# A change to a kernel

A Trainium2 kernel in raw Bass. Each change is traced through the code before it is run; then its result is given, and at the end why.

## The inputs

The reference program's inputs, by name, type and shape:

~~~text
L0_attn_x: float32 [4, 2048, 256]
L0_attn_in_proj_w: float32 [1024, 256]
L0_attn_conv_w: float32 [512, 1, 4]
L0_attn_conv_b: float32 [512]
L0_attn_x_proj_w: float32 [96, 512]
L0_attn_dt_proj_w: float32 [512, 64]
L0_attn_dt_proj_b: float32 [512]
L0_attn_A_log: float32 [512, 16]
L0_attn_out_proj_w: float32 [256, 512]
L0_ffn_Wg_DN: float32 [256, 8]
L0_ffn_Wl1_ND2H: float32 [8, 256, 1024]
L0_ffn_Wl2_NHD: float32 [8, 512, 256]
L0_c: float32 [4, 256]
L0_wmod: float32 [256, 1536]
~~~

## The kernel

This version passes the check below. Parts that the changes do not touch are left out, as marked.

~~~python
from contextlib import ExitStack
import concourse.bass as bass
from concourse import mybir
F32 = mybir.dt.float32
I32 = mybir.dt.int32
ALU = mybir.AluOpType
ACT = mybir.ActivationFunctionType
AX_X = mybir.AxisListType.X
P = 128
BATCH, SEQ, D = 4, 2048, 256
DI, DT_RANK, STATE, KCONV = 512, 64, 16, 4
NEXP, H = 8, 512
NR = NEXP - 1
T = 512
NCHUNK = BATCH * SEQ // T
CPB = SEQ // T
TT = T // P
KD = D // P
KI = DI // P
DS = 32
NSET = DI // DS
NF = P // DS
NG = STATE // NF
SPC = P // DS
RING = 8
# ... lines 26 to 29 left out
NTILE = BATCH * SEQ // P
SLOT_TILES = NTILE + NR - 1
DT_ROWS = DT_RANK + 1
PROJ = DT_ROWS + 2 * STATE
SHARED_SETS = (2, 5, 7, 10, 13, 15)
UBUF = 3
OWN_SETS = tuple(s for s in range(NSET) if s not in SHARED_SETS)
EMPTY = 1 << 20
# ... lines 38 to 158 stand in the diff
        sem = lambda n: ctx.enter_context(nc.semaphore(n))
        sb = lambda n, s: ctx.enter_context(nc.sbuf_tensor(n, s, F32))
        ps = lambda n, s: ctx.enter_context(nc.psum_tensor(n, s, F32))
        xin = sb("xin", [P, TT, D])
        hT = xin[:].rearrange("p t d -> p (t d)").rearrange("p (k t) -> p k t", k=KD)
        stats, mv = sb("stats", [P, TT, 6]), sb("mv", [P, TT, 2])
        var, mean, rstd, shift = (sb(n, [P, TT]) for n in ("var", "mean", "rstd", "shift"))
        xpad, us, res = t["xpad"], sb("us", [P, 2, KI, T]), sb("res", [P, 2, KI, T])
        xdbl = sb("xdbl", [PROJ, T])
        delta, xres = sb("delta", [P, KI, T]), sb("xres", [P, TT, D])
        d_rep, u_rep = sb("d_rep", [P, 2, KI, T]), sb("u_rep", [P, UBUF, T])
# ... lines 170 to 177 stand in the diff
        xdbl_made, dt_made, db_made, out_made = sem("xdbl_made"), sem("dt_made"), sem("db_made"), sem("out_made")
        halo_ready = sem("halo_ready")
        xs_ready, us_pre, us_ready, res_pre, res_ready = sem("xs_ready"), sem("us_pre"), sem("us_ready"), sem("res_pre"), sem("res_ready")
        xdbl_ready, bc_kept, bc_loaded = sem("xdbl_ready"), sem("bc_kept"), sem("bc_loaded")
        abs_ready, exp_ready, log_ready, delta_ready, du_ready = sem("abs_ready"), sem("exp_ready"), sem("log_ready"), sem("delta_ready"), sem("du_ready")
# ... lines 183 to 188 left out
        block = ctx.enter_context(nc.Block())
# ... lines 190 to 208 left out
        known = lambda c: isinstance(c, int)
# ... lines 210 to 225 left out
        before = holders()
# ... lines 227 to 244 left out
        def _(sp):
            def load_x(f):
                sp.dma_start(xin[:], x_in[f]).then_inc(x_loaded, 16)
            def load_w_out(b):
                sp.dma_start(t["w_out"][:], wout_dram[b]).then_inc(wout_loaded, 16)
# ... lines 250 to 268 left out
            def spread_u(c, i, par):
                q, j = divmod(SHARED_SETS[i], KI)
                hold(sp, du_ready, c + 1, held)
                if not (known(c) and c == 0 and i < UBUF):
                    hold(sp, dbu_shared, N_SHARED * c + i - UBUF + 1, held)
                for nf in range(NF):
                    sp.dma_start(u_rep[DS * nf:DS * nf + DS, i % UBUF], us[DS * q:DS * q + DS, par, j, :]).then_inc(urep_loaded[i % UBUF], 16)
            def body(c, m):
# ... lines 277 to 292 left out
                spread_u(c, UBUF + 1, par)
# ... lines 294 to 296 left out
                    load_x(c + 2)
                spread_u(c, UBUF + 2, par)
                if has_front(c):
# ... lines 300 to 312 stand in the diff
            sp.wait_ge(x1_ready, 2 * NCHUNK)
            sp.dma_start(x1_out[NCHUNK - 1], xres[:]).then_inc(x1_stored, 16)
            sp.wait_ge(x1_stored, 16 * NCHUNK)
        @block.tensor
        def _(pe):
# ... lines 318 to 324 left out
                        last = nc.tensor.transpose(ps_[:, tt * P:(tt + 1) * P], xin[:, tt, j * P:(j + 1) * P], t["ident"][:])
# ... lines 326 to 329 left out
                        last = nc.tensor.matmul(ps_[:, :], t["w_in"][:, k, col:col + P], hT[:, k, :], start=(k == 0), stop=(k == KD - 1))
# ... lines 331 to 333 left out
                        last = nc.tensor.matmul(ps_[:, :], t["w_conv"][:, j, k, :], xpad[:, j, k:k + T], start=(k == 0), stop=(k == KCONV - 1))
# ... lines 335 to 337 left out
                        last = nc.tensor.matmul(ps_[0:PROJ, :], t["w_x"][:, k, :], us[:, 1 - par, k, :], start=(k == 0), stop=(k == KI - 1))
                elif kind in ("DT", "DB"):
                    pe.wait_ge(xdbl_ready, f + 1)
                    last = nc.tensor.matmul(ps_[:, :], t["w_dt"][:, j * P:(j + 1) * P], xdbl[0:DT_ROWS, :], start=True, stop=True)
# ... lines 342 to 348 left out
                            last = nc.tensor.matmul(ps_[:, h * D:(h + 1) * D], res[:, 1 - par, k, tt * P:(tt + 1) * P], t["w_out"][:, k, :],
                                                    start=(k == 0), stop=(k == KI - 1))
                last.then_inc(made[kind], 1)
            def spread_u(c, s, par):
                i = OWN_SETS.index(s)
                q, j = divmod(s, KI)
                if i == 0:
                    pe.wait_ge(du_ready, c + 1)
                if not (known(c) and c == 0 and i < 2):
                    pe.wait_ge(dbu_own, N_OWN * c + i - 1)
                nc.tensor.matmul(u_ps[:, i % 2, :], t["spread"][DS * q:DS * q + DS].rearrange("p f d -> p (f d)"), us[DS * q:DS * q + DS, par, j, :],
                                 start=True, stop=True, tile_position=(DS * q, 0)).then_inc(u_made, 1)
# ... lines 361 to 366 left out
                        last = nc.tensor.matmul(y_ps[DS * q:DS * q + DS, :], t["gather"][:], hs[:, (SPC * j + q) % RING, g, :],
                                                start=(g == 0), stop=(g == NG - 1), skip_group_check=True,
                                                tile_position=(0, DS * q))
                last.then_inc(y_ready, 1)
            def body(c, m):
                par = m % 2
                for s in range(NSET):
                    if s + 2 in OWN_SETS:
                        spread_u(c, s + 2, par)
# ... lines 376 to 379 left out
                        sum_states(c - 1, KI - 1)
                    if s > SPC and s % SPC == SUM_AT:
# ... lines 382 to 393 stand in the diff
                group(g, NCHUNK, NCHUNK - 1, 0)
        @block.scalar
        def _(act):
            def halo(f, m):
                act.wait_ge(conv_made, KI * f)
                nc.scalar.activation(xpad[:, :, 0:KCONV - 1], t["none"][:] if m == 0 else xpad[:, :, T:T + KCONV - 1], ACT.Copy).then_inc(halo_ready, 1)
# ... lines 400 to 443 left out
            def silu_u(f, half):
                act.wait_ge(us_pre, KI * f + KI)
                nc.scalar.activation(us[:, half], us[:, half], ACT.Silu).then_inc(us_ready, 1)
                nc.scalar.preload_act_table_set("natural_log_exp_and_others")
# ... lines 448 to 456 left out
            def exps(c, s):
                q, j = divmod(s, KI)
                if j == 0:
                    act.wait_ge(drep_loaded[q % 2], 16 * NF * (2 * c + q // 2 + 1))
                for g in range(NG):
                    u = NG * s + g
                    if g == NG - 1:
                        if s:
                            save(c, s - 1)
                        elif has_back(c):
# ... lines 467 to 473 stand in the diff
            def save(c, s):
                act.wait_ge(scan_done, NG * (NSET * c + s + 1))
                nc.scalar.activation(state[:, NG * s:NG * s + NG], hs[:, s % RING, :, T - 1], ACT.Copy).then_inc(state_saved, 1)
            def body(c, m):
                for s in range(NSET):
                    exps(c, s)
                    for g in evict.get(s, []):
                        ahead = 2 if g in early and s >= EARLY else 1
                        if has_ahead(c) if ahead == 2 else has_front(c):
                            group(g, c + ahead, (m + ahead) % CPB)
                    if has_front(c):
                        if s == SILU_AT:
                            silu_u(c + 1, (m + 1) % 2)
# ... lines 487 to 489 left out
                            exp_delta(c + 1)
                        if s == LOG_AT:
# ... lines 492 to 501 stand in the diff
                    logs(0)
            silu_res(0, 0)
# ... lines 504 to 511 left out
        def _(dve):
# ... lines 513 to 523 left out
            def add_delta(f, j):
# ... lines 525 to 527 left out
                nc.vector.scalar_tensor_tensor(out=delta[:, j, :], in0=ps_[:, :], scalar=0.0, in1=delta[:, j, :],
                                               op0=ALU.max, op1=ALU.add).then_inc(delta_ready, 1)
            def states_in(c, s, par):
                i = OWN_SETS.index(s)
                dve.wait_ge(u_made, N_OWN * c + i + 1)
                if s % KI == 0 and not (known(c) and c == 0 and s < RING):
# ... lines 534 to 539 stand in the diff
                if s in OWN_SETS:
                    dve.wait_ge(dbu_own, N_OWN * c + OWN_SETS.index(s) + 1)
# ... lines 542 to 545 left out
                for g in range(NG):
                    u = NG * s + g
                    dve.wait_ge(da_ready, NG * NSET * c + u + 1)
                    nc.vector.tensor_tensor_scan(hs[:, s % RING, g, :], dA[:, u % ABANK, :], hs[:, s % RING, g, :], state[:, u:u + 1] if m else 0.0,
                                                 ALU.mult, ALU.add).then_inc(scan_done, 1)
# ... lines 551 to 561 left out
            def body(c, m):
                par = m % 2
                states_in(c, 0, par)
                for s in range(NSET):
# ... lines 566 to 578 left out
                        gate_y(c, s // SPC - 1, par)
                    if has_front(c):
# ... lines 581 to 588 stand in the diff
            residual(NCHUNK, 0)
            residual(NCHUNK, 1)
        @block.gpsimd
        def _(pool):
            def rsqrt(f):
                hold(pool, stats_ready, f + 1, held)
                nc.gpsimd.tensor_scalar(var[:], mv[:, :, 1], EPS, None, ALU.add).then_inc(rstd_step, 1)
                nc.gpsimd.tensor_scalar(mean[:], mv[:, :, 0], -1.0, None, ALU.mult).then_inc(rstd_step, 1)
                hold(pool, rstd_step, 3 * f + 2, held)
                nc.gpsimd.tensor_tensor(rstd[:], var[:], t["mhalf"][:, 0:TT], ALU.pow).then_inc(rstd_step, 1)
                hold(pool, rstd_step, 3 * f + 3, held)
                nc.gpsimd.tensor_tensor(shift[:], mean[:], rstd[:], ALU.mult).then_inc(shift_ready, 1)
            def weigh_u(f, half):
                hold(pool, delta_ready, KI * (f + 1), held)
                pool.wait_ge(us_ready, f + 1)
                pool.wait_ge(xdbl_made, f + 1)
# ... lines 605 to 610 stand in the diff
                if not (known(c) and c == 0 and s < RING):
                    pool.wait_ge(y_ready, SPC * c + (s - RING) // KI + 1)
                nc.gpsimd.tensor_tensor(hs[:, s % RING], u_rep[:, i % UBUF, :].unsqueeze(1).to_broadcast([P, NG, T]),
                                        b_rep[:, par, :].rearrange("p (g t) -> p g t", g=NG), ALU.mult).then_inc(dbu_shared, 1)
            def weigh_states(c, s, par):
                hold(pool, state_saved, NSET * c + s + 1, held)
                if s == 0:
                    pool.wait_ge(bc_loaded, 16 * 2 * NF * (c + 1))
                nc.gpsimd.tensor_tensor(hs[:, s % RING, :, :], hs[:, s % RING, :, :],
                                        c_rep[:, par, :].rearrange("p (g t) -> p g t", g=NG), ALU.mult).then_inc(hc_ready, 1)
            def body(c, m):
                par = m % 2
                for s in range(NSET):
                    weigh_states(c, s, par)
                    for n in SHARED_AT.get(s, ()):
                        if n > s:
                            states_in(c, n, par)
                        elif has_front(c):
                            states_in(c + 1, n, 1 - par)
                    if s == RSTD_AT and has_ahead(c):
# ... lines 631 to 645 stand in the diff
        sem = lambda n: ctx.enter_context(nc.semaphore(n))
        sb = lambda n, s, dt=F32: ctx.enter_context(nc.sbuf_tensor(n, s, dt))
        ps = lambda n, s: ctx.enter_context(nc.psum_tensor(n, s, F32))
        mod2, wg = sb("mod2_sb", [P, 3, BATCH, D]), sb("wg_sb", [P, KD, NEXP])
        w1s, w2s = sb("w1s", [P, KD, 2 * H]), sb("w2s", [P, KI, D])
        x1, h2, h2T = sb("x1_sb", [P, 2, TT, D]), sb("h2", [P, 2, TT, D]), sb("h2T", [P, 2, KD, T])
        stats, mv, var, rstd = sb("stats2", [P, TT, 6]), sb("mv2", [P, TT, 2]), sb("var2", [P, TT]), sb("rstd2", [P, TT])
        gs = sb("gs", [P, 6, TT])
# ... lines 654 to 657 left out
        y_ps, l_ps = ps("y2_ps", [P, 2, D]), ps("l_ps", [P, TT, NEXP])
        w_loaded, w_routed, x1_loaded = sem("w2_loaded"), sem("w_routed"), [sem("x1_loaded0"), sem("x1_loaded1")]
        held = sem("held3")
        empty_set, slots_set, ln_step, var_ready, rstd_ready = sem("empty_set"), sem("slots_set"), sem("ln2_step"), sem("var2_ready"), sem("rstd2_ready")
        h2_step, h2_ready, h2_stored = sem("h2_step"), sem("h2_ready"), [sem("h2_stored0"), sem("h2_stored1")]
# ... lines 663 to 666 left out
        block = ctx.enter_context(nc.Block())
# ... lines 668 to 675 left out
        def _(sp):
            def load(c, par):
                sp.dma_start(x1[:, par], x1_in[c]).then_inc(x1_loaded[par], 16)
            def body(c, par, k, more):
                if more:
                    if not first(c):
                        hold(sp, acc_stored[1 - par], 16 * ((c + 1) // 2), held)
                    load(c + 1, 1 - par)
                sp.wait_ge(h2_ready, c + 1)
                sp.dma_start(rows_out[0, c], h2[:, par]).then_inc(h2_stored[par], 16)
# ... lines 686 to 692 stand in the diff
            bodies(sp, body)
            sp.wait_ge(empty_set, 2)
            sp.dma_start(slots_dram.rearrange("(p k) w -> p k w", p=P), empty[:]).then_inc(slots_set, 16)
            sp.wait_ge(slots_set, 16)
            for par in range(2):
                sp.wait_ge(h2_stored[par], 16 * NCHUNK // 2)
                sp.wait_ge(acc_stored[par], 16 * NCHUNK // 2)
        @block.gpsimd
        def _(pool):
            def rsqrt(c):
                pool.wait_ge(var_ready, c + 1)
                nc.gpsimd.tensor_tensor(rstd[:], var[:], t["mhalf"][:, 0:TT], ALU.pow).then_inc(rstd_ready, 1)
            nc.gpsimd.memset(empty[:, :, 0], EMPTY).then_inc(empty_set, 1)
            nc.gpsimd.memset(empty[:, :, 1], 0).then_inc(empty_set, 1)
            rsqrt(0)
            bodies(pool, lambda c, par, k, more: rsqrt(c + 1) if more else None)
        @block.tensor
        def _(pe):
# ... lines 711 to 716 left out
                        last = nc.tensor.transpose(t_ps[:, k, tt * P:(tt + 1) * P], h2[:, par, tt, k * P:(k + 1) * P], t["ident"][:])
# ... lines 718 to 755 left out
        def _(act):
# ... lines 757 to 780 left out
        def _(dve):
            def layernorm(c, par, k):
# ... lines 783 to 791 left out
                nc.vector.tensor_scalar(var[:], mv[:, :, 1], EPS, None, ALU.add).then_inc(var_ready, 1)
            def modulate(c, par, k):
# ... lines 794 to 796 left out
                    dve.wait_ge(turned, KD * (c - 1))
                for tt in range(TT):
# ... lines 799 to 807 stand in the diff
                dve.wait_ge(logits_kept, c + 1)
                own = t["logits"][:, bass.ds(TT * c, TT), NR]
                nc.vector.tensor_tensor(gs[:, 0, :], own, own, ALU.subtract).then_inc(gate_step, 1)
            def gate_out(c):
# ... lines 812 to 814 left out
                nc.vector.tensor_tensor(gs[:, 3, :], gs[:, 1, :], gs[:, 2, :], ALU.mult).then_inc(gate_step, 1)
# ... lines 816 to 847 left out
def routing_program(nc, t, slots_dram):
    NE = NTILE * NR
    with ExitStack() as ctx:
        sem = lambda n: ctx.enter_context(nc.semaphore(n))
        sb = lambda n, s, dt=F32: ctx.enter_context(nc.sbuf_tensor(n, s, dt))
        logits, meta, owner = t["logits"], t["meta"], t["owner"]
        ex, p, mask, one, work = (sb(n, [P, NTILE, NR]) for n in ("ex", "prob", "mask", "one", "work"))
        mx, sm, rs, pm, taken, ss, pos = (sb(n, [P, NTILE]) for n in ("mx", "sm", "rs", "pm", "taken", "ss", "pos"))
        below, ones, each128, kidx = sb("below", [P, P]), sb("ones", [P, P]), sb("each128", [P, NTILE]), sb("kidx", [P, SLOT_TILES])
        incl, more = sb("incl", [P, NR, NTILE]), sb("more", [P, NR, NTILE])
        nt, tend, base, own = sb("nt", [P, NR]), sb("tend", [P, NR]), sb("base", [P, NR]), sb("own", [P, SLOT_TILES])
# ... lines 859 to 861 left out
        consts, tri, step, exped, counted = sem("consts"), sem("tri"), sem("step"), sem("exped"), sem("counted")
        onehot, slots_ready, scattered, loaded = sem("onehot"), sem("slots_ready"), sem("scattered"), sem("loaded")
        shifted = sem("shifted")
        block = ctx.enter_context(nc.Block())
        @block.gpsimd
        def _(pool):
            nc.gpsimd.memset(below[:], 1.0).then_inc(tri, 1)
            nc.gpsimd.memset(ones[:], 1.0).then_inc(consts, 1)
            nc.gpsimd.iota(each128[:], pattern=[[P, NTILE]], base=0, channel_multiplier=0, allow_small_or_imprecise_dtypes=True).then_inc(consts, 1)
            nc.gpsimd.iota(kidx[:], pattern=[[1, SLOT_TILES]], base=0, channel_multiplier=0, allow_small_or_imprecise_dtypes=True).then_inc(consts, 1)
            nc.gpsimd.iota(info[:, :, 0], pattern=[[P, NTILE]], base=0, channel_multiplier=1).then_inc(consts, 1)
            pool.wait_ge(tri, 1)
            nc.gpsimd.affine_select(out=below[:], in_=below[:], compare_op=ALU.is_gt, fill=0.0, base=0,
                                    pattern=[[1, P]], channel_multiplier=-1).then_inc(consts, 1)
            pool.wait_ge(slots_ready, 1)
            pool.wait_ge(consts, 5)
            for j in range(NTILE):
                nc.gpsimd.indirect_dma_start(slots_dram, bass.IndirectOffsetOnAxis(slot[:, j:j + 1], 0), info[:, j, :], None).then_inc(scattered, 16)
        @block.sync
        def _(sp):
            sp.wait_ge(scattered, 16 * NTILE)
            sp.dma_start(slots[:], slots_dram.rearrange("(p k) w -> p k w", p=P)).then_inc(loaded, 16)
            sp.wait_ge(loaded, 16)
        @block.scalar
        def _(act):
            act.wait_ge(shifted, 1)
            nc.scalar.activation(ex[:], ex[:], ACT.Exp).then_inc(exped, 1)
        @block.tensor
        def _(pe):
            pe.wait_ge(onehot, 1)
            pe.wait_ge(consts, 5)
            flat = lambda x: x[:].rearrange("p j e -> p (j e)")
            nc.tensor.matmul(flat(prefix), below[:], flat(one), start=True, stop=True)
            nc.tensor.matmul(flat(total), ones[:], flat(one), start=True, stop=True).then_inc(counted, 1)
        @block.vector
        def _(dve):
# ... lines 898 to 952 left out
def experts_program(nc, t, rows_dram, gb_dram, out):
    NB, AHEAD = 6, 4
    with ExitStack() as ctx:
        sem = lambda n: ctx.enter_context(nc.semaphore(n))
        sb = lambda n, s, dt=F32: ctx.enter_context(nc.sbuf_tensor(n, s, dt))
        ps = lambda n, s: ctx.enter_context(nc.psum_tensor(n, s, F32))
        cur, rows, gbr = sb("cur", [P, NB, 4], I32), sb("rows_sb", [P, NB, 2 * D]), sb("gbr", [P, NB, D])
# ... lines 960 to 962 left out
        t_ps, ht_ps, y_ps = ps("t5_ps", [P, KD, P]), ps("ht5_ps", [P, KI, P]), ps("y5_ps", [P, D])
# ... lines 964 to 968 left out
        block = ctx.enter_context(nc.Block())
# ... lines 970 to 985 left out
        def _(pool):
            def fetch(k, q, n):
                if not first(k, NB):
                    pool.wait_ge(stored[q], 16 * n)
                nc.gpsimd.tensor_copy(cur[:, q, :], t["meta"][:, k, :]).then_inc(cur_ready, 1)
                hold(pool, cur_ready, k + 1, held)
                nc.gpsimd.indirect_dma_start(rows[:, q, :], None, rows_dram, bass.IndirectOffsetOnAxis(cur[:, q, 0:1], 0)).then_inc(fetched[q], 16)
                nc.gpsimd.indirect_dma_start(gbr[:, q, :], None, gb_dram, bass.IndirectOffsetOnAxis(cur[:, q, 1:2], 0)).then_inc(fetched[q], 16)
            def store(k, q, n):
                hold(pool, out_ready, k + 1, held)
                nc.gpsimd.indirect_dma_start(out, bass.IndirectOffsetOnAxis(cur[:, q, 2:3], 0), outr[:, q, :], None,
                                             bounds_check=BATCH * SEQ - 1, oob_is_err=False).then_inc(stored[q], 16)
            def body(at):
                if not first(at(0)[0], 1):
                    store(*at(-1))
                if not is_last(at(0)[0], AHEAD):
                    fetch(*at(AHEAD))
            for k in range(AHEAD):
                fetch(*tile_at(k, 0))
            bodies(pool, body, straight=(N - 2) % NB + NB)
            store(*tile_at(N - 1, 0))
            for q in range(NB):
                pool.wait_ge(stored[q], 16 * ((N - 1 - q) // NB + 1))
        @block.tensor
        def _(pe):
# ... lines 1011 to 1015 left out
                    last = nc.tensor.transpose(t_ps[:, i, :], rows[:, q, i * P:(i + 1) * P], t["ident"][:])
# ... lines 1017 to 1032 left out
                    last = nc.tensor.transpose(ht_ps[:, i, :], hid[:, q % 2, i * P:(i + 1) * P], t["ident"][:])
# ... lines 1034 to 1057 left out
        def _(act):
# ... lines 1059 to 1082 left out
        def _(dve):
            def combine(k, q, n):
                dve.wait_ge(y_made, k + 1)
                dve.wait_ge(fetched[q], 32 * n + 32)
                nc.vector.scalar_tensor_tensor(out=outr[:, q, :], in0=y_ps[:, :], scalar=cur[:, q, 3:4].bitcast(F32), in1=gbr[:, q, :],
                                               op0=ALU.mult, op1=ALU.mult).then_inc(y_used, 1)
                dve.wait_ge(y_used, k + 1)
                nc.vector.tensor_tensor(outr[:, q, :], outr[:, q, :], rows[:, q, D:2 * D], ALU.add).then_inc(out_ready, 1)
            def body(at):
                k, q, n = at(0)
                dve.wait_ge(silu_ready, k + 1)
                if not first(k, 2):
                    dve.wait_ge(hid_turned, k - 1)
                nc.vector.tensor_tensor(hid[:, q % 2, :], z[:, q % 2, 0, :], sg[:, q % 2, :], ALU.mult).then_inc(hid_ready, 1)
                if not first(k, 1):
                    combine(*at(-1))
            bodies(dve, body)
# ... lines 1100 to 1107 stand in the diff
    with ExitStack() as ctx:
        sb = lambda n, s: ctx.enter_context(nc.sbuf_tensor(n, s, F32))
        keep = {"ident": sb("ident", [P, P]), "mhalf": sb("mhalf", [P, 8])}
        with ExitStack() as inner:
            sb = lambda n, s: inner.enter_context(nc.sbuf_tensor(n, s, F32))
            t = keep | {
                "gather": sb("gather", [P, DS]), "spread": sb("spread", [P, NF, DS]), "state": sb("state", [P, NSET * NG]), "xpad": sb("xpad", [P, KI, T + KCONV - 1]),
                "a": sb("a", [P, NSET * NG]), "cw": sb("cw", [P, KI, KCONV]), "cb": sb("cb", [P, KI]), "row_one": sb("row_one", [P, 1]),
# ... lines 1116 to 1128 stand in the diff
    import numpy as np
    a = {k: np.asarray(v) for k, v in x.items()}
    c = np.ascontiguousarray
    by_group = lambda w: w.reshape(KI, SPC, DS, -1).transpose(1, 0, 2, 3).reshape(DI, -1)
    return {
        "x": c(a["L0_attn_x"].reshape(BATCH * SEQ, D)),
        "w_in": c(np.concatenate([a["L0_attn_in_proj_w"][:DI], by_group(a["L0_attn_in_proj_w"][DI:])]).T), "conv_w": c(a["L0_attn_conv_w"].reshape(KI, P, KCONV).transpose(1, 0, 2)),
        "conv_b": c(a["L0_attn_conv_b"].reshape(KI, P).T),
# ... lines 1137 to 1142 left out
def kernel(**inputs):
# ... lines 1144 to 1147 left out
    ins = {k[3:]: nc.dram_tensor(k, v.shape, mybir.dt.from_np(v.dtype), kind="ExternalInput").ap() for k, v in arrays.items()}
# ... lines 1149 to 1152 left out
~~~

## The check

Each version is built for the chip and then run in the instruction-level simulator with its race detector on. The run must end, and the outputs must be finite and agree with the reference within bounds. A version can fail by a data race, a semaphore race, a deadlock, NaN or inf, wrong values, a read of memory that it has not written, or a refusal by the build. The simulator fills memory that was never written with NaN and refuses most reads of bytes that still belong to an earlier tile.

## Change 1, to the kernel above

~~~diff
--- before.py
+++ after.py
@@ -38,121 +38,7 @@
 def hold(eng, sem, value, held):
     eng.wait_ge(sem, value)
     eng.sem_inc(held, 1)
-def setup_program(nc, ins, t, mod2_dram, gb_dram, wout_dram):
-    with ExitStack() as ctx:
-        sem = lambda n: ctx.enter_context(nc.semaphore(n))
-        sb = lambda n, s: ctx.enter_context(nc.sbuf_tensor(n, s, F32))
-        cT, cs, csb = sb("cT", [P, KD, BATCH]), sb("cs", [P, KD, BATCH]), sb("csb", [P, BATCH, KD, P])
-        wmod, rows, mod2 = sb("wmod", [P, KD, 6 * D]), sb("rows", [P, 4, D]), sb("mod2", [P, 3, BATCH, D])
-        pos, ga = sb("posm", [P, 2, D]), sb("ga", [P, BATCH, D])
-        w_raw, w_ga = sb("w_raw", [P, KI, D]), sb("w_ga", [P, BATCH, KI, D])
-        pc = ctx.enter_context(nc.psum_tensor("pc", [P, 2 * KD, BATCH], F32))
-        pr = ctx.enter_context(nc.psum_tensor("pr", [P, 2, 2, D], F32))
-        c_loaded, zeroed, selectors = sem("c_loaded"), sem("zeroed"), sem("selectors")
-        w_loaded, c_silu, c_spread = sem("w_loaded"), sem("c_silu"), sem("c_spread")
-        cols_ready, cols_kept, row_ready, row_kept = sem("cols_ready"), sem("cols_kept"), sem("row_ready"), sem("row_kept")
-        rows_step, a_loaded, a_exp, mod2_stored = sem("rows_step"), sem("a_loaded"), sem("a_exp"), sem("mod2_stored")
-        scaled, scaled_stored = sem("scaled"), sem("scaled_stored")
-        block = ctx.enter_context(nc.Block())
-        @block.sync
-        def _(sp):
-            sp.dma_start(cT[:], ins["c"]).then_inc(c_loaded, 16)
-            sp.dma_start(wmod[:], ins["wmod"].rearrange("(k p) n -> p k n", p=P)).then_inc(c_loaded, 16)
-            sp.dma_start(t["a"][:], ins["a_cols"]).then_inc(a_loaded, 16)
-            sp.dma_start(t["cw"][:], ins["conv_w"]).then_inc(w_loaded, 16)
-            sp.dma_start(t["cb"][:], ins["conv_b"]).then_inc(w_loaded, 16)
-            sp.dma_start(t["w_in"][:], ins["w_in"].rearrange("(k p) n -> p k n", p=P)).then_inc(w_loaded, 16)
-            sp.dma_start(t["w_x"][:], ins["w_x"].rearrange("(k p) n -> p k n", p=P)).then_inc(w_loaded, 16)
-            sp.dma_start(t["w_dt"][:], ins["w_dt"]).then_inc(w_loaded, 16)
-            sp.dma_start(w_raw[:], ins["w_out"].rearrange("(k p) n -> p k n", p=P)).then_inc(w_loaded, 16)
-            sp.wait_ge(w_loaded, 6 * 16)
-            sp.wait_ge(rows_step, 5 * BATCH)
-            sp.dma_start(mod2_dram, mod2[:]).then_inc(mod2_stored, 16)
-            sp.dma_start(gb_dram.rearrange("(o b) d -> o b d", o=1), mod2[0:1, 2]).then_inc(mod2_stored, 16)
-            sp.wait_ge(scaled, BATCH)
-            sp.dma_start(wout_dram.rearrange("b p k d -> p b k d"), w_ga[:]).then_inc(scaled_stored, 16)
-            sp.wait_ge(mod2_stored, 32)
-            sp.wait_ge(scaled_stored, 16)
-        @block.gpsimd
-        def _(pool):
-            nc.gpsimd.memset(t["ident"][:], 0.0).then_inc(zeroed, 1)
-            nc.gpsimd.memset(t["gather"][:], 0.0).then_inc(zeroed, 1)
-            nc.gpsimd.memset(t["row_one"][:], 0.0).then_inc(zeroed, 1)
-            nc.gpsimd.memset(t["none"][:], 0.0).then_inc(zeroed, 1)
-            nc.gpsimd.memset(t["mhalf"][:], -0.5).then_inc(zeroed, 1)
-            nc.gpsimd.memset(t["xpad"][:, :, 0:KCONV - 1], 0.0).then_inc(zeroed, 1)
-            pool.wait_ge(zeroed, 6)
-            nc.gpsimd.affine_select(out=t["ident"][:], in_=t["ident"][:], compare_op=ALU.not_equal, fill=1.0,
-                                    base=0, pattern=[[-1, P]], channel_multiplier=1).then_inc(selectors, 1)
-            nc.gpsimd.affine_select(out=t["row_one"][:], in_=t["row_one"][:], compare_op=ALU.not_equal, fill=1.0,
-                                    base=-DT_RANK, pattern=[[0, 1]], channel_multiplier=1).then_inc(selectors, 1)
-            for a in range(NF):
-                nc.gpsimd.affine_select(out=t["gather"][:], in_=t["gather"][:], compare_op=ALU.not_equal, fill=1.0,
-                                        base=-DS * a, pattern=[[-1, DS]], channel_multiplier=1).then_inc(selectors, 1)
-                pool.wait_ge(selectors, 3 + a)
-        @block.scalar
-        def _(act):
-            act.wait_ge(c_loaded, 2 * 16)
-            nc.scalar.activation(cs[:], cT[:], ACT.Silu).then_inc(c_silu, 1)
-            act.wait_ge(a_loaded, 16)
-            nc.scalar.activation(t["a"][:], t["a"][:], ACT.Exp).then_inc(a_exp, 1)
-        @block.vector
-        def _(dve):
-            dve.wait_ge(c_silu, 1)
-            for b in range(BATCH):
-                for kc in range(KD):
-                    last = nc.vector.tensor_copy(csb[:, b, kc, :], cs[:, kc, b:b + 1].to_broadcast([P, P]))
-            last.then_inc(c_spread, 1)
-            dve.wait_ge(a_exp, 1)
-            nc.vector.tensor_scalar(t["a"][:], t["a"][:], -1.0, None, ALU.mult)
-            dve.wait_ge(selectors, 2 + NF)
-            nc.vector.tensor_copy(t["spread"][:], t["gather"][:].unsqueeze(1).to_broadcast([P, NF, DS]))
-            dve.wait_ge(w_loaded, 6 * 16)
-            for j in range(KI):
-                for k in range(KCONV):
-                    nc.vector.tensor_scalar(t["w_conv"][:, j, k, :], t["ident"][:], t["cw"][:, j, k:k + 1], None, ALU.mult)
-            dve.wait_ge(cols_ready, 1)
-            nc.vector.tensor_copy(t["sa"][:], pc[:, 0:KD, :])
-            nc.vector.tensor_scalar(t["ca"][:], pc[:, KD:2 * KD, :], 1.0, None, ALU.add).then_inc(cols_kept, 1)
-            step = 0
-            for b in range(BATCH):
-                dve.wait_ge(row_ready, b + 1)
-                nc.vector.tensor_copy(rows[:, 0:2, :], pr[:, 0, :, :]).then_inc(rows_step, 1)
-                nc.vector.tensor_copy(mod2[:, 1, b, :], pr[:, 1, 0, :])
-                nc.vector.tensor_scalar(mod2[:, 0, b, :], pr[:, 1, 1, :], 1.0, None, ALU.add).then_inc(row_kept, 1)
-                dve.wait_ge(rows_step, step + 1)
-                nc.vector.tensor_scalar(pos[:], rows[:, 0:2, :], 0.0, None, ALU.is_ge)
-                nc.vector.tensor_scalar(rows[:, 2:4, :], rows[:, 0:2, :], -1.0, None, ALU.mult).then_inc(rows_step, 1)
-                dve.wait_ge(rows_step, step + 2)
-                nc.vector.tensor_tensor(rows[:, 2:4, :], rows[:, 2:4, :], rows[:, 0:2, :], ALU.max)
-                nc.vector.tensor_scalar(pos[:], pos[:], 2.0, -1.0, ALU.mult, ALU.add).then_inc(rows_step, 1)
-                dve.wait_ge(rows_step, step + 3)
-                nc.vector.tensor_scalar(rows[:, 2:4, :], rows[:, 2:4, :], 0.25, None, ALU.max).then_inc(rows_step, 1)
-                dve.wait_ge(rows_step, step + 4)
-                nc.vector.tensor_tensor(ga[:, b, :], rows[:, 2, :], pos[:, 0, :], ALU.mult)
-                nc.vector.tensor_tensor(mod2[:, 2, b, :], rows[:, 3, :], pos[:, 1, :], ALU.mult).then_inc(rows_step, 1)
-                step += 5
-                dve.wait_ge(rows_step, step)
-                nc.vector.tensor_tensor(w_ga[:, b], w_raw[:], ga[:, b:b + 1, :].to_broadcast([P, KI, D]), ALU.mult).then_inc(scaled, 1)
-        @block.tensor
-        def _(pe):
-            pe.wait_ge(c_loaded, 2 * 16)
-            pe.wait_ge(c_silu, 1)
-            for n in range(2 * KD):
-                for kc in range(KD):
-                    last = nc.tensor.matmul(pc[:, n, :], wmod[:, kc, n * P:(n + 1) * P], cs[:, kc, :],
-                                            start=(kc == 0), stop=(kc == KD - 1))
-            last.then_inc(cols_ready, 1)
-            pe.wait_ge(c_spread, 1)
-            for b in range(BATCH):
-                if b:
-                    pe.wait_ge(row_kept, b)
-                for n, part in enumerate((2, 5, 3, 4)):
-                    for kc in range(KD):
-                        last = nc.tensor.matmul(pr[:, n // 2, n % 2, :], csb[:, b, kc, :], wmod[:, kc, part * D:(part + 1) * D],
-                                                start=(kc == 0), stop=(kc == KD - 1))
-                last.then_inc(row_ready, 1)
-def mamba_program(nc, ins, t, bc_dram, x1_dram, wout_dram):
+def mamba_program(nc, ins, t, bc_dram, x1_dram, wout_dram, mod_dram, gb_dram):
     x_in = ins["x"].rearrange("(c t p) d -> c p t d", t=TT, p=P)
     x1_out = x1_dram.rearrange("(c t p) d -> c p t d", t=TT, p=P)
     with ExitStack() as ctx:
@@ -170,8 +56,23 @@
         b_rep, c_rep = sb("b_rep", [P, 2, NG * T]), sb("c_rep", [P, 2, NG * T])
         hs = sb("hs", [P, RING, NG, T])
         state = t["state"]
+        cT, cs = sb("cT", [P, KD, BATCH]), sb("cs", [P, KD, BATCH])
+        scratch = hs[:, RING // 2:].rearrange("p r g t -> p (r g t)")
+        wmod = scratch[:, 0:6 * KD * D].rearrange("p (k n) -> p k n", k=KD)
+        sign, size = (scratch[0:BATCH, 6 * KD * D + 2 * D * i:6 * KD * D + 2 * D * (i + 1)].rearrange("p (w d) -> p w d", w=2) for i in range(2))
+        w_ga = scratch[:, 8 * KD * D:8 * KD * D + BATCH * KI * D].rearrange("p (b k d) -> p b k d", b=BATCH, k=KI)
+        rows = b_rep[0:BATCH, 1, 0:4 * D].rearrange("p (w d) -> p w d", w=4)
+        w_raw = c_rep[:, 1, 0:KI * D].rearrange("p (k d) -> p k d", k=KI)
+        ga = c_rep[:, 1, KI * D:KI * D + BATCH * D].rearrange("p (b d) -> p b d", b=BATCH)
         banks = [ps(f"bank{i}", [P, T]) for i in range(NBANK)]
         y_ps, u_ps, dA = ps("y_ps", [P, T]), ps("u_ps", [P, 2, T]), ps("dA", [P, ABANK, T])
+        cols_ps = y_ps[:, 0:2 * KD * BATCH].rearrange("p (n b) -> p n b", n=2 * KD)
+        rows_ps = dA[0:BATCH, 0:2, :].rearrange("p i (w d) -> p (i w) d", w=2)
+        zeroed, selectors, made_conv = sem("zeroed"), sem("selectors"), sem("made_conv")
+        c_loaded, a_loaded, w_in_loaded, w_loaded, wmod_loaded, raw_loaded = (sem(n) for n in ("c_loaded", "a_loaded", "w_in_loaded", "w_loaded", "wmod_loaded", "raw_loaded"))
+        a_exp, a_ready, c_silu, cols_ready, cols_kept = sem("a_exp"), sem("a_ready"), sem("c_silu"), sem("cols_ready"), sem("cols_kept")
+        rows_made, rows_kept, rows_step, mod_stored, ga_loaded = sem("rows_made"), sem("rows_kept"), sem("rows_step"), sem("mod_stored"), sem("ga_loaded")
+        scaled, scaled_stored = sem("scaled"), sem("scaled_stored")
         x_loaded, stats_ready, rstd_step, shift_ready, xn_ready = sem("x_loaded"), sem("stats_ready"), sem("rstd_step"), sem("shift_ready"), sem("xn_ready")
         ln_step, hT_ready = sem("ln_step"), sem("hT_ready")
         turned, xs_made, res_made, conv_made = sem("turned"), sem("xs_made"), sem("res_made"), sem("conv_made")
@@ -300,13 +201,33 @@
                     spread_bc(c + 1, 1 - par)
                     spread_delta(c + 1, 0)
                     spread_u(c + 1, 0, 1 - par)
+            sp.dma_start(t["a"][:], ins["a_cols"]).then_inc(a_loaded, 16)
+            sp.dma_start(cT[:], ins["c"]).then_inc(c_loaded, 16)
             load_x(0)
-            load_w_out(0)
+            wmod_in = ins["wmod"].rearrange("(k p) n -> p k n", p=P)
+            sp.dma_start(wmod[:, :, 0:2 * D], wmod_in[:, :, 0:2 * D]).then_inc(c_loaded, 16)
+            sp.dma_start(t["w_in"][:], ins["w_in"].rearrange("(k p) n -> p k n", p=P)).then_inc(w_in_loaded, 16)
+            sp.dma_start(t["cw"][:], ins["conv_w"]).then_inc(w_loaded, 16)
+            sp.dma_start(t["cb"][:], ins["conv_b"]).then_inc(w_loaded, 16)
+            sp.dma_start(t["w_x"][:], ins["w_x"].rearrange("(k p) n -> p k n", p=P)).then_inc(w_loaded, 16)
+            sp.dma_start(t["w_dt"][:], ins["w_dt"]).then_inc(w_loaded, 16)
+            sp.dma_start(wmod[:, :, 2 * D:], wmod_in[:, :, 2 * D:]).then_inc(wmod_loaded, 16)
+            sp.dma_start(w_raw, ins["w_out"].rearrange("(k p) n -> p k n", p=P)).then_inc(raw_loaded, 16)
+            sp.wait_ge(rows_step, 4)
+            sp.dma_start(mod_dram.rearrange("w b d -> b w d"), rows).then_inc(mod_stored, 16)
+            sp.dma_start(gb_dram, rows[:, 3]).then_inc(mod_stored, 16)
+            sp.wait_ge(mod_stored, 32)
+            sp.dma_start(ga.rearrange("p b d -> p (b d)"), mod_dram[0].rearrange("b d -> (b d)").partition_broadcast(P)).then_inc(ga_loaded, 16)
+            sp.wait_ge(ga_loaded, 16)
             sp.wait_ge(res_made, KI)
             load_x(1)
             spread_bc(0, 0)
+            sp.wait_ge(scaled, BATCH)
+            sp.dma_start(wout_dram.rearrange("b p k d -> p b k d"), w_ga).then_inc(scaled_stored, 16)
             spread_delta(0, 0)
             spread_u(0, 0, 0)
+            sp.wait_ge(scaled_stored, 16)
+            load_w_out(0)
             bodies(sp, body)
             sp.wait_ge(x1_stored, 16 * (NCHUNK - 1))
             sp.dma_start(xres[:], x_in[NCHUNK - 1]).then_inc(xres_loaded, 16)
@@ -382,12 +303,32 @@
                         sum_states(c, s // SPC - 1)
                     if s + 2 >= NSET and has_front(c):
                         spread_u(c + 1, s + 2 - NSET, 1 - par)
+            pe.wait_ge(c_loaded, 2 * 16)
+            pe.wait_ge(c_silu, 1)
+            for n in range(2 * KD):
+                for kc in range(KD):
+                    last = nc.tensor.matmul(cols_ps[:, n, :], wmod[:, kc, n * P:(n + 1) * P], cs[:, kc, :], start=(kc == 0), stop=(kc == KD - 1))
+            last.then_inc(cols_ready, 1)
+            pe.wait_ge(selectors, 2 + NF)
             for g in front:
+                if g == ("XS", 0):
+                    pe.wait_ge(w_in_loaded, 16)
+                if g == ("CV", 0):
+                    pe.wait_ge(made_conv, 1)
+                if g == ("RS", 0):
+                    pe.wait_ge(wmod_loaded, 16)
+                    for i in range(2):
+                        for kc in range(KD):
+                            last = nc.tensor.matmul(rows_ps[:, 2 * i:2 * i + 2, :].rearrange("p w d -> p (w d)"), cs[:, kc, :],
+                                                    wmod[:, kc, 2 * D * (i + 1):2 * D * (i + 2)], start=(kc == 0), stop=(kc == KD - 1))
+                    last.then_inc(rows_made, 1)
+                if g == ("XP", 0):
+                    pe.wait_ge(w_loaded, 4 * 16)
                 group(g, -1, 0, 1)
+            spread_u(0, 0, 0)
+            spread_u(0, 1, 0)
             for g in early:
                 group(g, -1, 1, 0)
-            spread_u(0, 0, 0)
-            spread_u(0, 1, 0)
             bodies(pe, body)
             sum_states(NCHUNK - 1, KI - 1)
             for g in back:
@@ -467,7 +408,10 @@
                             save(c - 1, NSET - 1)
                     if u >= ABANK:
                         act.wait_ge(scan_done, NG * NSET * c + u - ABANK + 1)
-                    elif not (known(c) and c == 0):
+                    elif known(c) and c == 0:
+                        act.wait_ge(rows_kept, 1)
+                        act.wait_ge(a_ready, 1)
+                    else:
                         last = max(v for v in range(NG * NSET) if v % ABANK == u)
                         act.wait_ge(scan_done, NG * NSET * (c - 1) + last + 1)
                     nc.scalar.activation(dA[:, u % ABANK, :], d_rep[:, q % 2, j, :], ACT.Exp, scale=t["a"][:, u:u + 1]).then_inc(da_ready, 1)
@@ -492,10 +436,19 @@
                             logs(c + 1)
                     if s == NORM_AT and has_ahead(c):
                         normalize(c + 2)
+            act.wait_ge(a_loaded, 16)
+            nc.scalar.activation(t["a"][:], t["a"][:], ACT.Exp).then_inc(a_exp, 1)
+            act.wait_ge(c_loaded, 16)
+            nc.scalar.activation(cs[:], cT[:], ACT.Silu).then_inc(c_silu, 1)
             normalize(0)
+            act.wait_ge(cols_kept, 1)
             for g in front:
+                if g == ("CV", 0):
+                    act.wait_ge(w_loaded, 4 * 16)
+                if g == ("RS", 0):
+                    silu_u(0, 0)
                 if g == ("XP", 0):
-                    silu_u(0, 0)
+                    act.wait_ge(selectors, 2 + NF)
                 group(g, 0, 0, first=True)
                 if g == ("DT", KI - 1):
                     exp_delta(0)
@@ -534,6 +487,8 @@
                     dve.wait_ge(y_ready, SPC * c + (s - RING) // KI + 1)
                 if s == 0:
                     dve.wait_ge(bc_loaded, 16 * 2 * NF * (c + 1))
+                if known(c) and c == 0 and s == RING // 2:
+                    dve.wait_ge(scaled_stored, 16)
                 nc.vector.tensor_tensor(hs[:, s % RING], u_ps[:, i % 2, :].unsqueeze(1).to_broadcast([P, NG, T]),
                                         b_rep[:, par, :].rearrange("p (g t) -> p g t", g=NG), ALU.mult).then_inc(dbu_own, 1)
             def scan_set(c, s, m):
@@ -581,8 +536,39 @@
                         for j in DELTA_AT.get(s, ()):
                             add_delta(c + 1, j)
             layernorm(0)
+            dve.wait_ge(selectors, 2 + NF)
+            nc.vector.tensor_copy(t["spread"][:], t["gather"][:].unsqueeze(1).to_broadcast([P, NF, DS]))
+            dve.wait_ge(cols_ready, 1)
+            nc.vector.tensor_copy(t["sa"][:], cols_ps[:, 0:KD, :])
+            nc.vector.tensor_scalar(t["ca"][:], cols_ps[:, KD:2 * KD, :], 1.0, None, ALU.add).then_inc(cols_kept, 1)
+            dve.wait_ge(w_loaded, 4 * 16)
+            for j in range(KI):
+                for k in range(KCONV):
+                    last = nc.vector.tensor_scalar(t["w_conv"][:, j, k, :], t["ident"][:], t["cw"][:, j, k:k + 1], None, ALU.mult)
+            last.then_inc(made_conv, 1)
+            dve.wait_ge(a_exp, 1)
+            nc.vector.tensor_scalar(t["a"][:], t["a"][:], -1.0, None, ALU.mult).then_inc(a_ready, 1)
+            dve.wait_ge(rows_made, 1)
+            nc.vector.tensor_copy(rows[:, 0::3], rows_ps[:, 0::3, :]).then_inc(rows_step, 1)
+            nc.vector.tensor_copy(rows[:, 1], rows_ps[:, 1, :])
+            nc.vector.tensor_scalar(rows[:, 2], rows_ps[:, 2, :], 1.0, None, ALU.add).then_inc(rows_kept, 1)
+            dve.wait_ge(rows_step, 1)
+            nc.vector.tensor_scalar(sign, rows[:, 0::3], 0.0, None, ALU.is_ge)
+            nc.vector.scalar_tensor_tensor(out=size, in0=rows[:, 0::3], scalar=-1.0, in1=rows[:, 0::3], op0=ALU.mult, op1=ALU.max).then_inc(rows_step, 1)
+            dve.wait_ge(rows_step, 2)
+            nc.vector.tensor_scalar(sign, sign, 2.0, -1.0, ALU.mult, ALU.add).then_inc(rows_step, 1)
+            dve.wait_ge(rows_step, 3)
+            nc.vector.scalar_tensor_tensor(out=rows[:, 0::3], in0=size, scalar=0.25, in1=sign, op0=ALU.max, op1=ALU.mult).then_inc(rows_step, 1)
+            dve.wait_ge(ga_loaded, 16)
+            dve.wait_ge(raw_loaded, 16)
+            for b in range(BATCH):
+                nc.vector.tensor_tensor(w_ga[:, b], w_raw, ga[:, b:b + 1, :].to_broadcast([P, KI, D]), ALU.mult).then_inc(scaled, 1)
             for j in range(KI):
                 add_delta(0, j)
+            dve.wait_ge(delta_ready, KI)
+            dve.wait_ge(us_ready, 1)
+            dve.wait_ge(xdbl_made, 1)
+            nc.vector.tensor_tensor(us[:, 0], delta[:], us[:, 0], ALU.mult).then_inc(du_ready, 1)
             layernorm(1)
             bodies(dve, body)
             gate_y(NCHUNK - 1, KI - 1, 1)
@@ -605,6 +591,8 @@
                 nc.gpsimd.tensor_tensor(us[:, half], delta[:], us[:, half], ALU.mult).then_inc(du_ready, 1)
             def states_in(c, s, par):
                 i = SHARED_SETS.index(s)
+                if known(c) and c == 0 and s == RING // 2 + 1:
+                    pool.wait_ge(scaled_stored, 16)
                 hold(pool, urep_loaded[i % UBUF], 16 * NF * (2 * c + i // UBUF + 1), held)
                 if s == SHARED_SETS[0]:
                     pool.wait_ge(bc_loaded, 16 * 2 * NF * (c + 1))
@@ -631,15 +619,29 @@
                         rsqrt(c + 2)
                     if s == DU_AT and has_front(c):
                         weigh_u(c + 1, 1 - par)
+            nc.gpsimd.memset(t["mhalf"][:], -0.5).then_inc(zeroed, 1)
+            nc.gpsimd.memset(t["ident"][:], 0.0).then_inc(zeroed, 1)
+            nc.gpsimd.memset(t["gather"][:], 0.0).then_inc(zeroed, 1)
+            nc.gpsimd.memset(t["row_one"][:], 0.0).then_inc(zeroed, 1)
+            nc.gpsimd.memset(t["none"][:], 0.0).then_inc(zeroed, 1)
+            nc.gpsimd.memset(xpad[:, :, 0:KCONV - 1], 0.0).then_inc(zeroed, 1)
+            pool.wait_ge(zeroed, 6)
+            nc.gpsimd.affine_select(out=t["ident"][:], in_=t["ident"][:], compare_op=ALU.not_equal, fill=1.0,
+                                    base=0, pattern=[[-1, P]], channel_multiplier=1).then_inc(selectors, 1)
+            nc.gpsimd.affine_select(out=t["row_one"][:], in_=t["row_one"][:], compare_op=ALU.not_equal, fill=1.0,
+                                    base=-DT_RANK, pattern=[[0, 1]], channel_multiplier=1).then_inc(selectors, 1)
+            for a in range(NF):
+                nc.gpsimd.affine_select(out=t["gather"][:], in_=t["gather"][:], compare_op=ALU.not_equal, fill=1.0,
+                                        base=-DS * a, pattern=[[-1, DS]], channel_multiplier=1).then_inc(selectors, 1)
+                pool.wait_ge(selectors, 3 + a)
             rsqrt(0)
-            weigh_u(0, 0)
             rsqrt(1)
             for s in range(NSET):
                 for n in SHARED_AT.get(s, ()):
                     if n <= s:
                         states_in(0, n, 0)
             bodies(pool, body)
-def shared_program(nc, ins, t, mod2_dram, x1_dram, rows_dram, slots_dram):
+def shared_program(nc, ins, t, mod_dram, x1_dram, rows_dram, slots_dram):
     x1_in = x1_dram.rearrange("(c t p) d -> c p t d", t=TT, p=P)
     rows_out = rows_dram.rearrange("(c t p) (w d) -> w c p t d", t=TT, p=P, w=2)
     with ExitStack() as ctx:
@@ -686,7 +688,7 @@
                 sp.wait_ge(acc_ready, c + 1)
                 sp.dma_start(rows_out[1, c], x1[:, par]).then_inc(acc_stored[par], 16)
             load(0, 0)
-            sp.dma_start(mod2[:], mod2_dram).then_inc(w_loaded, 16)
+            sp.dma_start(mod2[:].rearrange("p w b d -> p (w b d)"), mod_dram[1:4].rearrange("w b d -> (w b d)").partition_broadcast(P)).then_inc(w_loaded, 16)
             sp.dma_start(wg[:], ins["wg"].rearrange("(k p) n -> p k n", p=P)).then_inc(w_loaded, 16)
             sp.dma_start(w1s[:], ins["w1"][NEXP - 1].rearrange("(k p) n -> p k n", p=P)).then_inc(w_loaded, 16)
             sp.dma_start(w2s[:], ins["w2"][NEXP - 1].rearrange("(k p) n -> p k n", p=P)).then_inc(w_loaded, 16)
@@ -799,9 +801,9 @@
                     last = nc.vector.tensor_scalar(h2[:, par, tt, :], x1[:, par, tt, :], mv[:, tt, 0:1], rstd[:, tt:tt + 1], ALU.subtract, ALU.mult)
                 last.then_inc(h2_step, 1)
                 dve.wait_ge(h2_step, 2 * c + 1)
-                nc.vector.tensor_tensor(h2[:, par], h2[:, par], mod2[:, 0, bass.ds(c // CPB, 1), :].to_broadcast([P, TT, D]), ALU.mult).then_inc(h2_step, 1)
+                nc.vector.tensor_tensor(h2[:, par], h2[:, par], mod2[:, 1, bass.ds(c // CPB, 1), :].to_broadcast([P, TT, D]), ALU.mult).then_inc(h2_step, 1)
                 dve.wait_ge(h2_step, 2 * c + 2)
-                nc.vector.tensor_tensor(h2[:, par], h2[:, par], mod2[:, 1, bass.ds(c // CPB, 1), :].to_broadcast([P, TT, D]), ALU.add).then_inc(h2_ready, 1)
+                nc.vector.tensor_tensor(h2[:, par], h2[:, par], mod2[:, 0, bass.ds(c // CPB, 1), :].to_broadcast([P, TT, D]), ALU.add).then_inc(h2_ready, 1)
             def gate_in(c):
                 dve.wait_ge(logits_made, c + 1)
                 nc.vector.tensor_copy(t["logits"][:, bass.ds(TT * c, TT), :], l_ps[:]).then_inc(logits_kept, 1)
@@ -1100,8 +1102,7 @@
             combine(*tile_at(N - 1, 0))
 def build(nc, ins, out):
     dram = lambda n, s: nc.dram_tensor(n, s, F32, kind="Internal").ap()
-    mod2_dram = dram("mod2_rows", [P, 3, BATCH, D])
-    gb_dram, rows_dram = dram("gb_rows", [BATCH, D]), dram("token_rows", [BATCH * SEQ, 2 * D])
+    mod_dram, gb_dram, rows_dram = dram("mod_rows", [4, BATCH, D]), dram("gb_rows", [BATCH, D]), dram("token_rows", [BATCH * SEQ, 2 * D])
     slots_dram = nc.dram_tensor("slots_list", [P * SLOT_TILES, 2], I32, kind="Internal").ap()
     bc_dram, x1_dram = dram("bc_rows", [2 * STATE, T]), dram("x1", [BATCH * SEQ, D])
     wout_dram = dram("w_out_rows", [BATCH, P, KI, D])
@@ -1116,13 +1117,12 @@
                 "w_in": sb("w_in", [P, KD, 2 * DI]), "w_x": sb("w_x", [P, KI, PROJ]), "w_dt": sb("w_dt", [DT_ROWS, DI]),
                 "w_out": sb("w_out", [P, KI, D]), "w_conv": sb("w_conv", [P, KI, KCONV, P]), "sa": sb("sa", [P, KD, BATCH]),
                 "ca": sb("ca", [P, KD, BATCH]), "none": sb("none", [P, KI, KCONV - 1])}
-            setup_program(nc, ins, t, mod2_dram, gb_dram, wout_dram)
-            mamba_program(nc, ins, t, bc_dram, x1_dram, wout_dram)
+            mamba_program(nc, ins, t, bc_dram, x1_dram, wout_dram, mod_dram, gb_dram)
         with ExitStack() as inner:
             sb = lambda n, s, dt=F32: inner.enter_context(nc.sbuf_tensor(n, s, dt))
             t = keep | {"w1r": sb("w1r", [P, NR, KD, 2 * H]), "w2r": sb("w2r", [P, NR, KI, D]), "logits": sb("logits", [P, NTILE, NEXP]),
                         "meta": sb("meta", [P, SLOT_TILES, 4], I32), "owner": sb("owner", [P, SLOT_TILES], I32)}
-            shared_program(nc, ins, t, mod2_dram, x1_dram, rows_dram, slots_dram)
+            shared_program(nc, ins, t, mod_dram, x1_dram, rows_dram, slots_dram)
             routing_program(nc, t, slots_dram)
             experts_program(nc, t, rows_dram, gb_dram, out)
 def laid_out(x):
~~~

### Trace

1. The diff, hunk by hunk.
 - `setup_program` is removed; `mamba_program` gains `mod_dram, gb_dram`.
 - New views lie in `hs` slots 4-7 (`wmod`, `sign`, `size`, `w_ga`), in `b_rep[0:4,1]` (`rows`), in `c_rep[:,1]` (`w_raw`, `ga`), in `y_ps` (`cols_ps`) and in `dA` banks 0-1 (`rows_ps`). New semaphores are declared.
 - SP prologue: loads on `a_loaded`, `c_loaded`, `w_in_loaded`, `w_loaded`, `wmod_loaded`, `raw_loaded`, then the stores and the broadcast.
 - PE prologue: modulation matmuls; `spread_u(0,…)` moves ahead of `early`.
 - ACT: `rows_kept` and `a_ready` waits in `exps`; Exp and Silu first; `silu_u` moves to RS.
 - DVE: `scaled_stored` wait, prologue work, and the chunk-0 product that increments `du_ready`.
 - Pool: `scaled_stored` wait, memsets and selectors; `weigh_u(0,0)` leaves.
 - `shared_program`: `mod2` comes from a broadcast and indices 0 and 1 swap. `build` allocates `mod_rows`.

2. Extents. `hs[:, 4:]` has 4*4*512 = 8192 floats. `wmod` takes 6*2*256 = 3072; `sign` and `size` take 3072-4095 (512 each); `w_ga` starts at 4096 and takes 4*4*256 = 4096, ending at 8192. `rows` takes 1024 of 2048; `w_raw` takes 1024 and `ga` the next 1024 of 2048. The views are disjoint and inside their tensors.

3. PSUM shapes. `cols_ps` is 4*4 = 16 floats. Each `rows_ps` pair is 2*256 = 512 fp32, exactly one 2 KiB bank, with four output partitions from `cs[:, kc, :]`. Neither output crosses a bank, and DVE evacuates both, which the Trainium skill's PSUM page permits.

4. Are the modulation rows still in the right order? `i=0` multiplies columns 2D..4D (parts 2, 3) and `i=1` parts 4, 5. Thus rows 0..3 are attention gate, shift, scale + 1, output gate. `mod_dram[1:4]` gives shift, scale, gate; `mod2[:, 1]` now multiplies and `mod2[:, 0]` adds. Old `mod2[:, 2]` was part 5 and is again part 5; `gb_dram` gets `rows[:, 3]`. The values agree. The clamp `max(-x, x)`, max 0.25, times ±1 also equals the old sequence.

5. Can scan states overwrite scratch that is still in use? DVE set 4 has `dve.wait_ge(scaled_stored, 16)` and Pool set 5 `pool.wait_ge(scaled_stored, 16)`. Slots 0-3 are outside. Later sets of each engine follow those waits. The store follows `scaled` = 4, which follows `ga_loaded`, `rows_step` and `rows_made`, so all `wmod` reads are earlier. `b_rep` and `c_rep` half 1 are next loaded inside SP's `bodies`, after `wait_ge(scaled_stored, 16)`. This region is closed.

6. Does ACT write `dA[0]` while `rows_ps` is read? `exps` in chunk 0 has `act.wait_ge(rows_kept, 1)`, attached to the last of the three DVE reads in the strict FIFO. `a_ready` covers the negated `t["a"]`. Closed by those two lines.

7. Cycle hunt. SP waits for `rows_step` 4: DVE needs `rows_made`, and PE reaches RS after CV, which needs `made_conv`. DVE signals that after `cols_ready` and `w_loaded`, whose DMAs SP issued earlier without waiting. DVE then needs `ga_loaded`, which SP issues right after `mod_stored` 32. `du_ready` needs `add_delta`, from the front groups, not `early`. PE's `spread_u(0,0,0)` waits for that product only, and no printed line makes it depend on `early`. The order of `front` is left out; the printed conditions show no loop.

8. Removed waits. `weigh_u` waited for delta, us and xdbl; the DVE replacement has all three: `delta_ready` KI, `us_ready` 1, `xdbl_made` 1. `du_ready` now gets one increment from DVE and later ones from Pool; Pool's next follows `hold(pool, delta_ready, KI * 2, held)`, and those delta increments come after DVE's product in its queue. Ordered.

9. Selectors. Six memsets, then `pool.wait_ge(zeroed, 6)`; selectors reach 2 + 4 = 6, and PE, DVE and ACT wait for `2 + NF` = 6. `spread` has no increment of its own, but the later DVE `du_ready` precedes PE's use of it.

10. Partial waits on DMA semaphores. SP issues
 `sp.dma_start(cT[:], ins["c"]).then_inc(c_loaded, 16)`
 then `load_x(0)`, then
 `sp.dma_start(wmod[:, :, 0:2 * D], …).then_inc(c_loaded, 16)`
 with no wait between. Both are in flight and the final value is 32. PE waits for `2 * 16`, the whole. ACT, however, has
 `act.wait_ge(c_loaded, 16)`
 `nc.scalar.activation(cs[:], cT[:], ACT.Silu)`.
 Could 16 be reached without all of `cT`? The Trainium skill's DMA page says that completion is not FIFO per issuing engine, that each participating engine posts its own share, and that two DMAs in flight on one semaphore can fill each other's count; it asks for one semaphore per in-flight transfer.

11. Testing the suspicion with numbers. Say 15 increments of `cT` have landed; one from `wmod` makes 16, and Silu starts with part of `cT` outstanding. Equally, all 16 from `wmod` meet the wait. Is there another order? `act.wait_ge(a_loaded, 16)` before it covers only `t["a"]`, loaded by a separate DMA. `load_x` has its own semaphore and SP does not wait on it. The removed code had `act.wait_ge(c_loaded, 2 * 16)`, which was a full count. Nothing printed closes the question, so the wait at 16 can be met by different increments.

12. The sibling semaphores. `w_loaded` has four DMAs and every wait is 64; `mod_stored` has two and its wait is 32; `a_loaded`, `w_in_loaded`, `wmod_loaded`, `raw_loaded`, `ga_loaded` and `scaled_stored` have one each. Only `c_loaded` is waited for below its total while both transfers are open.

13. Weighing. The wait is at the very start of ACT's stream, before any other suspect place. An ambiguous wait is visible to a race detector whatever the actual landing order; the unordered read of `cT` is its consequence. Values would probably come right on a schedule where `cT` lands first, so the forecast is a semaphore race on `c_loaded`, ahead of any data race report. The remaining doubt is whether the detector takes two DMAs of one queue as ordered.

Verdict before the run: it fails with a semaphore race (chance of passing: 10 in 100).

### Result

The version failed with a semaphore race.

~~~text
SemaphoreRace: Activation (I-3062) waits for semaphore $103 c_loaded >= 16, which can be met by SP (I-53) (incremented it to 16) and also by SP (I-55) (incremented it to 32): on hardware the wait may pass after either.
~~~

## Trying a fix

Step 10 found it: I-3062 is likely the Silu behind `act.wait_ge(c_loaded, 16)`; I-53 and I-55 are likely the `cT` and first `wmod` loads, taking `c_loaded` to 16 and 32. Separate semaphores supply the cure; waiting for 32 would delay Silu until `wmod` lands.

~~~diff
--- before.py
+++ after.py
@@ -73,5 +73,5 @@
         a_exp, a_ready, c_silu, cols_ready, cols_kept = sem("a_exp"), sem("a_ready"), sem("c_silu"), sem("cols_ready"), sem("cols_kept")
         rows_made, rows_kept, rows_step, mod_stored, ga_loaded = sem("rows_made"), sem("rows_kept"), sem("rows_step"), sem("mod_stored"), sem("ga_loaded")
-        scaled, scaled_stored = sem("scaled"), sem("scaled_stored")
+        scaled, scaled_stored, wcols_loaded = sem("scaled"), sem("scaled_stored"), sem("wcols_loaded")
         x_loaded, stats_ready, rstd_step, shift_ready, xn_ready = sem("x_loaded"), sem("stats_ready"), sem("rstd_step"), sem("shift_ready"), sem("xn_ready")
         ln_step, hT_ready = sem("ln_step"), sem("hT_ready")
@@ -206,5 +206,5 @@
             load_x(0)
             wmod_in = ins["wmod"].rearrange("(k p) n -> p k n", p=P)
-            sp.dma_start(wmod[:, :, 0:2 * D], wmod_in[:, :, 0:2 * D]).then_inc(c_loaded, 16)
+            sp.dma_start(wmod[:, :, 0:2 * D], wmod_in[:, :, 0:2 * D]).then_inc(wcols_loaded, 16)
             sp.dma_start(t["w_in"][:], ins["w_in"].rearrange("(k p) n -> p k n", p=P)).then_inc(w_in_loaded, 16)
             sp.dma_start(t["cw"][:], ins["conv_w"]).then_inc(w_loaded, 16)
@@ -304,5 +304,5 @@
                     if s + 2 >= NSET and has_front(c):
                         spread_u(c + 1, s + 2 - NSET, 1 - par)
-            pe.wait_ge(c_loaded, 2 * 16)
+            pe.wait_ge(wcols_loaded, 16)
             pe.wait_ge(c_silu, 1)
             for n in range(2 * KD):
~~~

`c_loaded` then has one DMA and one total, 16, so only `cT` can meet the Silu wait. PE gets the `wmod` columns through `wcols_loaded` and `cT` through `c_silu`. One more semaphore is taken. The main risk is a later fault in the merged prologue that this early report hid; the printed scratch and PSUM handovers trace as ordered. Chance of passing: 77 in 100.

The patched version passed the check.

The run confirms that giving the `wmod` columns their own semaphore ends the race on `c_loaded`; the patched version was not run on a chip. It cures the fault and gives up no overlap, since Silu still waits for one DMA. One phrase of the forecast is wrong: PE reads `cs[:, kc, :]`, not `cT`, and `pe.wait_ge(c_silu, 1)` covers that read.

## Why change 1 failed

The rule is in the message, and the Trainium skill's DMA page supports it: a count that either of two open transfers can supply proves neither complete. A run on a chip could go wrong: Silu may read a partly landed `cT`. How often it would was not measured. Before the change, `act.wait_ge(c_loaded, 2 * 16)` took the full count of both DMAs.

The trace in hindsight. The forecast was right. Steps 10 and 11 decided it, by setting ACT's 16 against two open DMAs that total 32.

Step 13's doubt, whether the detector treats two DMAs of one queue as ordered, is settled: it does not for this wait. Step 7 left the order of `front` open; the patched version, which keeps that prologue, shows no deadlock in the simulator.

To carry over. When a wait on a DMA semaphore counts fewer increments than the semaphore receives, check that each increment it does not count is ordered after the wait or after the increments it counts; issue order on SP does not say which transfer supplied the count.
